# A change to a kernel

A Trainium2 kernel in raw Bass. Each change is traced through the code before it is run; then its result is given, and at the end why.

## The inputs

The reference program's inputs, by name, type and shape:

~~~text
x: float32 [16, 128, 256]
ctx_2048: float32 [16, 128, 256]
pos_BxS2: int32 [16, 128]
itok_BxS_4096_4607: int32 [16, 128]
L0_attn_wq: float32 [256, 256]
L0_attn_bq: float32 [256]
L0_attn_wk: float32 [256, 256]
L0_attn_bk: float32 [256]
L0_attn_wv: float32 [256, 256]
L0_attn_bv: float32 [256]
L0_attn_wo: float32 [256, 256]
L0_attn_bo: float32 [256]
L0_xattn_ssm_kernel: float32 [16, 256]
L0_xattn_D: float32 [16]
L0_ffn_gate_w: float32 [8, 256]
L0_ffn_w13: float32 [8, 512, 256]
L0_ffn_w2: float32 [8, 256, 256]
L0_ffn_sw1: float32 [256, 256]
L0_ffn_sw2: float32 [256, 256]
L0_ffn_sw3: float32 [256, 256]
L0_ffn_expert_bias: float32 [8]
L1_attn_Wq: float32 [256, 256]
L1_attn_Wk: float32 [256, 256]
L1_attn_Wv: float32 [256, 256]
L1_attn_Wo: float32 [256, 256]
L1_xattn_Wq: float32 [2048, 256]
L1_xattn_Wk: float32 [512, 256]
L1_xattn_Wv: float32 [512, 256]
L1_xattn_Wo: float32 [256, 2048]
L1_xattn_q_norm_w: float32 [128]
L1_xattn_k_norm_w: float32 [128]
L1_ffn_gate_w: float32 [16, 256]
L1_ffn_expert_gate_up: float32 [16, 352, 256]
L1_ffn_expert_down: float32 [16, 256, 176]
L1_ffn_shared_gate_up: float32 [1408, 256]
L1_ffn_shared_down: float32 [256, 704]
L1_ffn_shared_gate_vec: float32 [1, 256]
~~~

## The kernel

This version passes the check below. Parts that the changes do not touch are left out, as marked.

~~~python
from contextlib import ExitStack
import numpy as np
import concourse.bass as bass
from concourse import mybir
F32 = mybir.dt.float32
BF16 = mybir.dt.bfloat16
I32 = mybir.dt.int32
U32 = mybir.dt.uint32
ALU = mybir.AluOpType
ACT = mybir.ActivationFunctionType
AX = mybir.AxisListType
P = 128
NB = 16
D = 256
KC = D // P
NH = 16
LN_EPS = 1e-5
class Chain:
    def __init__(self, eng, sem, per, first=0):
        self.eng, self.sem, self.per, self.first = eng, sem, per, first
    def start(self, rnd):
        self.base, self.n = self.first + rnd * self.per, 0
    def link(self, ins):
        self.n += 1
        ins.then_inc(self.sem, 1)
        self.eng.wait_ge(self.sem, self.base + self.n)
    def end(self):
        assert self.n == self.per, (self.n, self.per)
class Loads:
# ... lines 30 to 39 left out
    def fetch(self, eng):
        for k, src in self.sources.items():
            eng.dma_start(self.tiles[k][:], src).then_inc(self.sem, 16)
# ... lines 43 to 58 left out
def rounds(eng, front, back):
    front(0)
    front(1)
    back(0)
    with eng.Fori(2, NB) as b:
        front(b)
        back(b - 1)
    back(NB - 1)
def periods(eng, period):
    def peeled(k):
        period(k, k % 2, lambda i: 0 <= k + i < NB)
    peeled(0)
    peeled(1)
    with eng.Fori(1, NB // 2 - 1) as j:
        for u in range(2):
            period(2 * j + u, u, lambda i: True)
    for k in range(NB - 2, NB + 2):
        peeled(k)
def each(eng, body, n=NB):
    body(0)
    with eng.Fori(1, n) as i:
        body(i)
def stage_semaphores(nc, ctx, prefix):
# ... lines 82 to 90 left out
def count(value):
    return max(value, 0) if isinstance(value, int) else value
def bcast(ap, n):
    return ap.unsqueeze(2).to_broadcast([ap.shape[0], ap.shape[1], n])
def layer_norm_stats(nc, link, r, stats, mv, ve, fence):
    link(nc.vector.bn_stats(stats[:, :], r))
    nc.vector.sem_inc(fence, 1)
    link(nc.vector.bn_aggr(mv[:, :], stats[:, :]))
    return nc.vector.tensor_scalar(ve[:, :], mv[:, 1:2], LN_EPS, None, ALU.add)
class ZeroRows:
# ... lines 101 to 104 left out
    def fetch(self, eng):
        for i in range(self.n):
            eng.dma_start(self.dram[i], self.rows).then_inc(self.sem, 16)
class Sorted:
# ... lines 109 to 122 left out
    def mark(self, nc, link, iota, idxf):
# ... lines 124 to 126 left out
        with nc.allow_low_precision(reason="the sums are 0 or 1"):
            link(nc.vector.tensor_reduce(self.mask[:, 4:4 + NB, :], self.oh.rearrange("p k b e -> p b e k"), AX.X, ALU.add))
# ... lines 129 to 137 left out
    def place(self, nc, link, ps_rank, ps_count):
        E, K, cum = self.E, self.K, self.cum
        link(nc.vector.tensor_scalar(self.tiles[:], ps_count, 1.0 / P, (P - 1) / P - (P - 1) / (2 * P), ALU.mult, ALU.add))
        link(nc.vector.tensor_scalar(cum[0][:, 8:8 + E], self.tiles[:], NEAREST, NEAREST, ALU.add, ALU.subtract))
# ... lines 142 to 144 left out
        link(nc.vector.tensor_tensor(self.base[:], self.upto, self.tiles[:], ALU.subtract))
# ... lines 146 to 149 left out
        link(nc.vector.tensor_reduce(self.slot.rearrange("p k b -> p (k b)"), self.slots.rearrange("p k b e -> p (k b) e"), AX.X, ALU.add))
        return nc.vector.tensor_copy(self.slot_u[:], self.slot[:])
    def experts(self, nc, link, number):
# ... lines 153 to 155 left out
        link(nc.vector.tensor_reduce(self.expf[:], self.past[:], AX.X, ALU.add))
# ... lines 157 to 161 left out
def mx_scales(nc, link, v, amax, scale, inv):
    link(nc.vector.tensor_reduce(amax, v, AX.X, ALU.max, apply_absolute_value=True))
# ... lines 164 to 166 left out
def mx_round(nc, link, v, m):
# ... lines 168 to 171 left out
    return nc.vector.tensor_tensor(v, v, m, ALU.subtract)
WG, WROWS, BL = 12, 4, 32
def attention_stage(nc, g, name, w, biases, causal, to_conv, ahead, mxw=None):
    HD = D // NH
    X, ident = g["X"], g["ident"]
    with ExitStack() as ctx:
        sb = lambda n, s, dt=F32: ctx.enter_context(nc.sbuf_tensor(f"{name}_{n}", s, dt))
        sem = stage_semaphores(nc, ctx, name)
# ... lines 180 to 186 stand in the diff
        kM = sb("kM", [P, KC, 2, P])
        vz = [sb(f"vz_{u}", [P, NH, 2 * HD]) for u in range(2)]
        if causal:
# ... lines 190 to 193 left out
        probT = sb("probT", [P, NH, P])
        rec, spread, one = sb("rec", [P, NH]), sb("spread", [P, NH, HD]), sb("one", [P, 1])
        recT = sb("recT", [P, KC, P])
        oT = sb("oT", [P, KC, P])
        res = sb("res", [P, D])
        if to_conv:
            xn = sb("xn", [P, D])
        stats, mv, ve, rstd = sb("stats", [P, 6]), sb("mv", [P, 2]), sb("ve", [P, 1]), sb("rstd", [P, 1])
        ps_s = ps("ps_s", [P, 4, 4, P])
        ps_qk = ps("ps_qk", [P, 2, KC, P])
        ps_xv = ps("ps_xv", [P, 2, D])
        ps_pT = ps("ps_pT", [P, 4, P])
        pT_bank = (ps_pT, ps_qk.rearrange("p i c s -> p (i c) s"))
        ps_o = ps("ps_o", [P, 2, KC, P])
        ps_y = ps_o.rearrange("p a c s -> p a (c s)")
# ... lines 209 to 213 left out
        rec_ready, spread_ready, rT_done, rT_in, y_done, y_read = sem("rec_ready"), sem("spread_ready"), sem("rT_done"), sem("rT_in"), sem("y_done"), sem("y_read")
        ve_ready, rstd_ready, xn_ready, x_out = sem("ve_ready"), sem("rstd_ready"), sem("xn_ready"), sem("x_out")
        nT_done, nT_in, zeros_set = sem("nT_done"), sem("nT_in"), sem("zeros_set")
        dback, fence = sem("dve_back"), sem("fence")
        PG = NH // 4
        GROUPS = (0, 2, 1, 3)
        if mxw:
            mx_dram, mxq = mxw
            NBL = WROWS * D // BL
            wv = [sb(f"wv{u}", [P, NBL, BL]) for u in range(2)]
            wm, wamax = sb("wm", [P, NBL, BL]), sb("wamax", [P, NBL])
            wscale, winv = ([sb(f"{n}{u}", [P, NBL]) for u in range(2)] for n in ("wscale", "winv"))
# ... lines 226 to 228 left out
        with nc.Block() as block:
            @block.sync
            def _(sp):
                def row(b):
                    sp.wait_ge(xT_done, b)
                    sp.dma_start(xs[:], X[:, b, :]).then_inc(xs_in, 16)
                def weights(i, u):
                    if not isinstance(i, int):
# ... lines 237 to 239 left out
                if mxw:
# ... lines 241 to 245 left out
                    with sp.Fori(1, WG // 2) as j:
# ... lines 247 to 256 left out
            def _(pe):
                pe.wait_ge(w.sem, w.total)
                pe.wait_ge(zeros_set, 1)
                def x_transposed(b):
                    pe.wait_ge(xs_in, 16 * b + 16)
                    pe.wait_ge(v_in, b)
                    for c in range(KC):
                        m = nc.tensor.transpose(ps_xv[:, 0, c * P:(c + 1) * P], xs[:, c * P:(c + 1) * P], ident[:])
# ... lines 265 to 294 left out
                def probs_transposed(b, i):
# ... lines 296 to 298 left out
                    for e in range(4):
                        m = nc.tensor.transpose(pT_bank[i % 2][:, e, :], prob[:, 4 * GROUPS[i] + e, :], ident[:])
                    m.then_inc(pT_done, 1)
# ... lines 302 to 311 stand in the diff
                            h = 8 * c + 2 * t + e
                            m = nc.tensor.matmul(ps_o[32 * t:32 * t + 32, 0, c, :], vz[u][:, h, :], probT[:, h, :],
                                                 start=e == 0, stop=e == 1)
                    if c == KC - 1:
# ... lines 316 to 332 stand in the diff
                def period(k, u, has):
                    if has(0):
                        scores(k)
                    if has(1):
                        x_transposed(k + 1)
# ... lines 338 to 346 stand in the diff
                    if has(1):
                        project(k + 1)
                    if has(-1):
                        values(k - 1, 1 - u, 1)
                        sums_transposed(k - 1)
                    if has(1):
# ... lines 353 to 358 stand in the diff
                periods(pe, period)
            @block.scalar
            def _(act):
                act.wait_ge(w.sem, w.total)
                if biases:
                    act.wait_ge(zeros_set, 1)
# ... lines 365 to 368 left out
                def queries(b):
                    act.wait_ge(qk_done, b + 1)
                    act.wait_ge(s_done, b)
                    for c in range(KC):
                        if biases:
                            m = nc.scalar.activation(qT[:, c, :], ps_qk[:, 0, c, :], ACT.Identity, bias=bqs[:, c:c + 1],
# ... lines 375 to 393 left out
                def sums_in(b):
                    act.wait_ge(rT_done, b + 1)
                    act.wait_ge(o_ready, b)
                    nc.scalar.copy(recT[:], ps_o[:, 1]).then_inc(rT_in, 1)
                def result_in(b):
                    act.wait_ge(nT_done, b + 1)
                    nc.scalar.copy(g["QT"][:, :, :, b], ps_o[:, 1]).then_inc(nT_in, 1)
                def period(k, u, has):
                    if has(1):
                        x_in(k + 1)
# ... lines 404 to 412 stand in the diff
                        exps(k, u, 0)
                        exps(k, u, 1)
                    if has(1):
                        queries(k + 1)
                    if has(-1):
                        sums_in(k - 1)
# ... lines 419 to 424 stand in the diff
            @block.vector
            def _(dve):
                dve.wait_ge(w.sem, w.total)
                if causal:
# ... lines 429 to 439 stand in the diff
                    dve.wait_ge(s_done, b)
                    for c in range(KC):
                        for e in range(2):
                            if biases:
# ... lines 444 to 449 left out
                def values_in(b, u):
# ... lines 451 to 456 left out
                    if biases:
# ... lines 458 to 461 left out
                def row_max(b):
                    dve.wait_ge(s_done, b + 1)
                    for i in range(2):
                        nc.vector.tensor_reduce(nmax[:, 2 * i:2 * i + 2], ps_s[:, 2 * i:2 * i + 2], AX.X, ALU.max,
# ... lines 466 to 470 left out
                def divide(b):
                    dve.wait_ge(pv_done, b + 1)
                    dve.wait_ge(rT_in, b + 1)
                    dve.wait_ge(y_done, b)
                    nc.vector.tensor_tensor(oT[:], ps_o[:, 0], recT[:], ALU.mult).then_inc(o_ready, 1)
# ... lines 476 to 486 stand in the diff
                    if to_conv:
                        dve.wait_ge(nT_done, b)
                        nc.vector.tensor_scalar(xn[:], res[:], mv[:, 0:1], rstd[:, 0:1], ALU.subtract,
                                                ALU.mult).then_inc(xn_ready, 1)
                    nc.vector.tensor_scalar(X[:, b, :], res[:], mv[:, 0:1], rstd[:, 0:1], ALU.subtract,
                                            ALU.mult).then_inc(x_out, 1)
                    dve.wait_ge(x_out, b + 1)
                    cb.end()
                if mxw:
                    cw = Chain(dve, dmx, 6)
# ... lines 497 to 500 left out
                def weights_rounded(i, u):
                    dve.wait_ge(wscaled, i + 1)
                    mx_round(nc, cw.link, wv[u][:], wm[:]).then_inc(wrounded, 1)
                    dve.wait_ge(wrounded, i + 1)
                    cw.end()
                def period(k, u, has):
                    quantise = mxw and not isinstance(k, int)
                    if has(-1):
                        reciprocals(k - 1, 1 - u)
                    if has(0):
                        row_max(k)
                    if quantise:
# ... lines 513 to 516 left out
                        divide(k - 1)
                    if has(1):
                        values_in(k + 1, 1 - u)
                    if quantise:
                        weights_rounded(k - 2, u)
                    if has(-1):
                        result(k - 1)
                keys(0)
                values_in(0, 0)
                periods(dve, period)
            @block.gpsimd
            def _(pool):
                def spread_reciprocals(b):
                    pool.wait_ge(rec_ready, b + 1)
                    pool.wait_ge(rT_done, b)
                    nc.gpsimd.tensor_tensor(spread[:], bcast(rec[:, :], HD), one[:, :].unsqueeze(2).to_broadcast([P, NH, HD]),
# ... lines 533 to 535 left out
                    nc.gpsimd.tensor_tensor(wv[u][:], wv[u][:], bcast(winv[u][:, :], BL), ALU.mult).then_inc(wscaled, 1)
                def weights_out(i, u):
                    pool.wait_ge(wrounded, i + 1)
                    nc.gpsimd.tensor_tensor(mxq[:, bass.ds(i, 1), :].rearrange("p a (n k) -> p (a n) k", k=BL), wv[u][:],
                                            bcast(wscale[u][:, :], BL), ALU.mult).then_inc(wq_ready, 1)
                def period(k, u, has):
                    quantise = mxw and not isinstance(k, int)
                    if has(-1):
                        spread_reciprocals(k - 1)
                    if quantise:
                        weights_scaled(k - 2, u)
                        weights_out(k - 2, u)
                    if has(-1):
                        pool.wait_ge(ve_ready, k)
                        nc.gpsimd.tensor_tensor(rstd[:, 0:1], ve[:, 0:1], g["mhalf"][:, 0:1], ALU.pow).then_inc(rstd_ready, 1)
                periods(pool, period)
def conv_stage(nc, g, w):
    H, I = 16, 8
    N = I * I * NB
    X, ident, QT = g["X"], g["ident"], g["QT"]
    with ExitStack() as ctx:
        sb = lambda n, s, dt=F32: ctx.enter_context(nc.sbuf_tensor(f"conv_{n}", s, dt))
# ... lines 558 to 564 left out
        os_, res, mv, ve, rstd = ([sb(f"{n}{u}", shape) for u in range(2)] for n, shape in (
            ("os", [P, KC, P]), ("res", [P, D]), ("mv", [P, 2]), ("ve", [P, 1]), ("rstd", [P, 1])))
# ... lines 567 to 570 left out
        kv_ready, y_done, y_read, out_ready = sem("kv_ready"), sem("y_done"), sem("y_read"), sem("out_ready")
# ... lines 572 to 574 left out
        with nc.Block() as block:
            @block.gpsimd
            def _(pool):
# ... lines 578 to 588 left out
                def row(b, u):
                    pool.wait_ge(ve_ready, b + 1)
                    pool.wait_ge(x_out, count(b - 1))
                    nc.gpsimd.tensor_tensor(rstd[u][:, 0:1], ve[u][:, 0:1], g["mhalf"][:, 0:1], ALU.pow).then_inc(rstd_ready, 1)
                rounds2(pool, row, nothing)
            @block.tensor
            def _(pe):
                def head_pair(k):
                    h = 2 * k
                    for u in range(2):
# ... lines 599 to 601 left out
                        pe.wait_ge(y_read, count(2 * (h + u) - 2))
# ... lines 603 to 609 left out
                pe.wait_ge(y_read, 2 * H)
                def row(b, u):
                    pe.wait_ge(os_in, b + 1)
                    pe.wait_ge(res_in, count(b - 1))
                    for c in range(KC):
                        m = nc.tensor.transpose(yT[u][:, c * P:(c + 1) * P], os_[u][:, c, :], ident[:])
# ... lines 616 to 632 left out
            def _(dve):
                dve.wait_ge(w.sem, w.total)
                cr = Chain(dve, chain, 2)
# ... lines 636 to 640 left out
                def head_pair(k, ahead=True):
                    for u in range(2):
                        h = 2 * k + u
                        dve.wait_ge(y_done, h + 1)
                        for c in range(KC):
                            q = QT[:, c, bass.ds(h * I, I), :].unsqueeze(2).to_broadcast([P, I, I, NB])
                            dve.wait_ge(out_ready, count(2 * h + c - 1))
                            nc.vector.tensor_tensor(prod[c][:], y[u][:, c], q, ALU.mult).then_inc(y_read, 1)
                        if ahead:
                            diagonal(h + 2, u)
                        for c in range(KC):
                            dve.wait_ge(y_read, 2 * h + c + 1)
                            nc.vector.tensor_reduce(outT[:, c, bass.ds(h * I, I), :], prod[c].rearrange("p i j b -> p j b i"),
                                                    AX.X, ALU.add).then_inc(out_ready, 1)
# ... lines 655 to 658 left out
                def front(b, u):
                    cr.start(b)
                    dve.wait_ge(oT_done, b + 1)
                    nc.vector.tensor_tensor(res[u][:], yT[u], X[:, b, :], ALU.add).then_inc(res_in, 1)
                    dve.wait_ge(res_in, b + 1)
                    dve.wait_ge(rstd_ready, count(b - 1))
                    layer_norm_stats(nc, cr.link, res[u][:], stats, mv[u], ve[u], fence).then_inc(ve_ready, 1)
                    cr.end()
                def back(b, u):
                    dve.wait_ge(rstd_ready, b + 1)
                    nc.vector.tensor_scalar(X[:, b, :], res[u][:], mv[u][:, 0:1], rstd[u][:, 0:1], ALU.subtract,
# ... lines 670 to 675 left out
def prepare_stage(nc, g, q, w13q, w2q, pos_dram, cos_t, sin_t, ahead):
    E = 8
    HF, N = RHD // 2, NB * 2
    with ExitStack() as ctx:
        sb = lambda n, s, dt=F32: ctx.enter_context(nc.sbuf_tensor(f"pr_{n}", s, dt))
# ... lines 681 to 686 left out
        with nc.Block() as block:
# ... lines 688 to 709 left out
            def _(dve):
                dve.wait_ge(loaded, 32)
                ch = Chain(dve, steps, 2 + 2 * 6 + 1)
# ... lines 713 to 715 left out
                for i, (quarter, shift) in enumerate(((0.0, 0.0), (0.25, np.pi / 2))):
                    ch.link(nc.vector.tensor_scalar(turns[:], ang[:], 1 / (2 * np.pi), quarter, ALU.mult, ALU.add))
                    ch.link(nc.vector.tensor_scalar(turns[:], turns[:], NEAREST, NEAREST, ALU.add, ALU.subtract))
# ... lines 719 to 728 left out
            def _(act):
                def pair(k):
                    for u in range(2):
                        i = 2 * k + u
                        act.wait_ge(t_done, i + 1)
                        if isinstance(k, int) and k >= E // 2:
# ... lines 735 to 747 left out
def mx_limits(nc, link, v, amax, least, most):
    link(nc.vector.tensor_reduce(amax, v, AX.X, ALU.max, apply_absolute_value=True))
# ... lines 750 to 759 left out
def sparse_mx_stage(nc, g, w, w13q, w2q, zeroed, xbuf, ybuf, ahead):
# ... lines 761 to 765 left out
    X, ident, ident_b = g["X"], g["ident"], g["ident_b"]
    with ExitStack() as ctx:
        sb = lambda n, s, dt=F32: ctx.enter_context(nc.sbuf_tensor(f"mx_{n}", s, dt))
        bank = [ctx.enter_context(nc.psum_tensor(f"mx_bank{i}", [P, 512], F32)) for i in (0, 1, 4, 5, 6, 7)]
# ... lines 770 to 791 left out
        stats, mv, ve, rstd = sb("stats", [P, 6]), sb("mv", [P, NB, 2]), sb("ve", [P, NB]), sb("rstd", [P, NB])
# ... lines 793 to 800 left out
        ps_y = [bank[2 + u].rearrange("p (t d) -> p t d", t=2) for u in range(2)]
# ... lines 802 to 813 left out
        sums, ve_ready, rstd_ready, x_out, dback, fence = (
            sem("sums"), sem("ve_ready"), sem("rstd_ready"), sem("x_out"), sem("dve_back"), sem("fence"))
        blocks = lambda a: a.rearrange("p t (n k) -> p (t n) k", k=MXBL)
        def groups(period, eng, lead, lag):
            def peeled(k):
                period(k // 2, k % 2, lambda i: 0 <= k + i < G)
            for k in range(-lead, 4):
                peeled(k)
            with eng.Fori(2, G // 2 - 1) as j:
                for u in range(2):
                    period(j, u, lambda i: True)
            for k in range(G - 2, G + lag):
                peeled(k)
        with nc.Block() as block:
            @block.sync
            def _(sp):
# ... lines 830 to 832 left out
                def period(j, u, has):
                    k = 2 * j + u
                    if has(0):
                        if not isinstance(k, int) or k >= 2:
# ... lines 837 to 842 left out
                groups(period, sp, 0, 2)
            @block.tensor
            def _(pe):
                pe.wait_ge(w.sem, w.total)
                def rows_transposed(i):
                    pe.wait_ge(qT_in, count(i - 1))
                    for r in range(QROWS):
                        for c in range(KC):
                            m = nc.tensor.transpose(ps_r[i % 2][:, r, c, :], X[:, QROWS * i + r, c * P:(c + 1) * P], ident[:])
# ... lines 852 to 863 left out
                def shared_transposed(r):
                    pe.wait_ge(sh_ready, r + 1)
                    for c in range(F // P):
                        m = nc.tensor.transpose(ps_t[:, c, :], sh[r % 2][:, c * P:(c + 1) * P], ident[:])
# ... lines 868 to 908 left out
                def group_down(k, e):
                    pe.wait_ge(qh_in, k + 1)
                    for t in range(T):
                        if t % 2 == 0:
                            pe.wait_ge(y_in, count(2 * (k - 1) + t // 2 + 1))
                        for c in range(F // P):
                            m = nc.tensor.matmul(ps_y[t // 2][:, t % 2, :], hqT[k % 2][:, t, c, :],
# ... lines 916 to 945 left out
            def _(act):
# ... lines 947 to 959 left out
                def weighted(i):
                    act.wait_ge(topn_ready, 1)
                    act.wait_ge(xq_ready, count(i - 1))
                    for r in range(QROWS):
                        b = QROWS * i + r
                        for k in range(K):
                            m = nc.scalar.activation(xv[i % 2][:, r, k, :], X[:, b, :], ACT.Copy, scale=topn[:, k, b:b + 1])
                    m.then_inc(xv_ready, 1)
                def period(j, u, has):
# ... lines 969 to 980 left out
                    if has(-1):
# ... lines 982 to 985 left out
                        for i in range(2):
# ... lines 987 to 989 left out
                            nc.scalar.copy(ysb[1 - u][:, 2 * i:2 * i + 2, :], ps_y[i]).then_inc(y_in, 1)
# ... lines 991 to 997 left out
                groups(period, act, 1, 1)
# ... lines 999 to 1004 left out
            def _(dve):
                ch = Chain(dve, steps, 11 + order.links())
# ... lines 1007 to 1022 left out
                ch.link(nc.vector.tensor_reduce(top.rearrange("p k b -> p (k b)"), order.slots.rearrange("p k b e -> p (k b) e"), AX.X, ALU.add))
# ... lines 1024 to 1031 left out
                cx = Chain(dve, dx, 8)
                def quantise(i):
# ... lines 1034 to 1040 left out
                    cx.link(nc.vector.tensor_tensor(v, v, m, ALU.subtract))
# ... lines 1042 to 1047 left out
                def accumulate(r):
                    dve.wait_ge(sy_done, r + 1)
                    nc.vector.tensor_tensor(acc[:, r, :], ps_sy, X[:, r, :], ALU.add).then_inc(acc_ready, 1)
                ch_ = Chain(dve, dh, 4)
                cc = Chain(dve, dc, 1)
                def period(j, u, has):
# ... lines 1054 to 1073 left out
                cb = Chain(dve, dback, 2 * NB)
                def combine(b):
# ... lines 1076 to 1080 left out
                    layer_norm_stats(nc, cb.link, acc[:, b, :], stats, mv[:, b, :], ve[:, b:b + 1], fence).then_inc(ve_ready, 1)
                def normalise(b):
                    dve.wait_ge(rstd_ready, b + 1)
                    nc.vector.tensor_scalar(X[:, b, :], acc[:, b, :], mv[:, b, 0:1], rstd[:, b:b + 1], ALU.subtract,
                                            ALU.mult).then_inc(x_out, 1)
                for i in range(NPAIR):
                    shared_hidden(i)
                    quantise(i)
# ... lines 1089 to 1092 left out
                groups(period, dve, 0, 1)
                cb.start(0)
# ... lines 1095 to 1109 left out
                cb.end()
                dve.wait_ge(x_out, NB)
            @block.gpsimd
            def _(pool):
# ... lines 1114 to 1121 left out
                def period(j, u, has):
                    k = 2 * j + u
                    if has(0):
# ... lines 1125 to 1127 left out
                        nc.gpsimd.tensor_tensor(hv[u][:], hv[u][:], hm[u][:], ALU.subtract).then_inc(hr_ready, 1)
                groups(period, pool, 0, 0)
# ... lines 1130 to 1139 left out
                for b in range(NB):
                    pool.wait_ge(ve_ready, b + 1)
                    nc.gpsimd.tensor_tensor(rstd[:, b:b + 1], ve[:, b:b + 1], g["mhalf"][:, 0:1], ALU.pow).then_inc(rstd_ready, 1)
# ... lines 1143 to 1146 left out
def rounds2(eng, front, back):
# ... lines 1148 to 1150 left out
    with eng.Fori(1, NB // 2) as k:
# ... lines 1152 to 1156 left out
def woven(eng, slot, n=8):
# ... lines 1158 to 1161 left out
    with eng.Fori(0, NB // 2 - 1) as k:
# ... lines 1163 to 1165 left out
def cross_stage(nc, g, w, ctx_rows, cos_t, sin_t, ahead):
    H, KH, HD, HF = 16, 4, RHD, RHD // 2
    REP, NG, NT, NP_ = H // KH, KH, 2, H // 2
    EPS, SCALE = 1e-6, float(np.float32(1.0) / np.sqrt(np.float32(HD)))
    X, ident = g["X"], g["ident"]
    with ExitStack() as ctx:
        sb = lambda n, s, dt=F32: ctx.enter_context(nc.sbuf_tensor(f"x_{n}", s, dt))
        ps = lambda n, s, dt=F32: ctx.enter_context(nc.psum_tensor(f"x_{n}", s, dt))
# ... lines 1174 to 1190 left out
        res = sb("res", [P, D])
        stats, mv, ve, rstd = sb("stats", [P, 6]), sb("mv", [P, 2]), sb("ve", [P, 1]), sb("rstd", [P, 1])
# ... lines 1193 to 1195 left out
        ps_y = ps_p.rearrange("p t e s -> p (t e s)")[:, 0:D]
        ps_o = ps("o", [P, REP, P])
        QBANK = (2, 3, 0, 1)
        sem = stage_semaphores(nc, ctx, "x")
        S = {n: sem(n) for n in (
            "xs_in", "cT_in", "xT_done", "xT_in", "k_done", "v_done", "v_in", "q_done", "ksq_ready", "qsq_ready",
            "k_parts", "k_mean", "q_parts", "k_ready", "kT_done", "kT_in", "q_ready", "qT_done", "qT_in", "q_mean", "rq_ready", "rs_ready",
            "tabs_ready", "s_done", "nb_ready", "exp_ready", "p_ready", "pT_done", "pT_in", "pv_done", "oT_in", "y_done", "y_read",
            "ve_ready", "rstd_ready", "x_out", "fence", "max_ready", "dve_back", "pool_front", "ns_ready", "rsum_ready")}
        with nc.Block() as block:
            @block.sync
            def _(sp):
                def row(b):
                    sp.wait_ge(S["xT_done"], b)
                    sp.dma_start(xs[:], X[:, b, :]).then_inc(S["xs_in"], 16)
                    sp.wait_ge(S["v_done"], 2 * b)
                    sp.dma_start(cT[:], ctx_rows[b] if isinstance(b, int) else
# ... lines 1213 to 1217 left out
            def _(pe):
# ... lines 1219 to 1224 left out
                def keys_transposed(b, i):
                    pe.wait_ge(S["k_ready"], NT * b + i + 1)
                    for h in range(KH):
                        m = nc.tensor.transpose(F[i][:, h, :], kr[i][:, h, :], ident[:])
# ... lines 1229 to 1231 left out
                def queries_transposed(b, j):
                    pe.wait_ge(S["q_ready"], NG * b + j + 1)
                    for h in range(REP):
                        m = nc.tensor.transpose(F[QBANK[j]][:, h, :], qr[:, j, h, :], ident[:])
                    m.then_inc(S["qT_done"], 1)
                def front(b, u, i):
                    if i == 0:
                        pe.wait_ge(S["xs_in"], 16 * b + 16)
                        pe.wait_ge(S["qT_in"], NG * b)
                        for c in range(KC):
                            m = nc.tensor.transpose(F[0][:, c, :], xs[:, c * P:(c + 1) * P], ident[:])
# ... lines 1243 to 1270 left out
                def probs_transposed(b, i):
                    pe.wait_ge(S["p_ready"], NP_ * b + i + 1)
                    pe.wait_ge(S["pT_in"], NP_ * b + i)
                    if i == 0:
                        pe.wait_ge(S["y_read"], b)
                    for e in range(2):
                        for kt in range(NT):
                            m = nc.tensor.transpose(ps_p[:, kt, e, :], prob[i % 2][:, e, kt * P:(kt + 1) * P], ident[:])
                    m.then_inc(S["pT_done"], 1)
                def values(b, u, j):
                    pe.wait_ge(S["pT_in"], NP_ * b + 2 * j + 2)
                    pe.wait_ge(S["oT_in"], NG * b + j)
                    for kt in range(NT):
                        m = nc.tensor.matmul(ps_o.rearrange("p r d -> p (r d)"), v[u][:, kt, j * HD:(j + 1) * HD],
                                             pT[j % 2][:, kt].rearrange("p r s -> p (r s)"), start=kt == 0, stop=kt == NT - 1)
                    m.then_inc(S["pv_done"], 1)
                def output(b):
                    for h in range(H):
                        if h % REP == 0:
                            pe.wait_ge(S["oT_in"], NG * b + h // REP + 1)
                        m = nc.tensor.matmul(ps_y, oT[:, h, :], wo[:, h, :], start=h == 0, stop=h == H - 1)
# ... lines 1292 to 1312 left out
            def _(act):
# ... lines 1314 to 1356 left out
                def values_in(b, j):
# ... lines 1358 to 1360 left out
                    nc.scalar.copy(oT[:, REP * j:REP * (j + 1), :], ps_o[:]).then_inc(S["oT_in"], 1)
# ... lines 1362 to 1381 left out
            def _(dve):
# ... lines 1383 to 1385 left out
                cb = Chain(dve, S["dve_back"], 2)
                def own_part(bank, which, own_, ss, sq):
                    nc.vector.tensor_reduce(ss, sq, AX.X, ALU.add)
# ... lines 1389 to 1433 left out
                def row_max(b, u, i):
# ... lines 1435 to 1438 left out
                    nc.vector.tensor_reduce(mx[:, hs], ps_s[i % 2][:], AX.X, ALU.max).then_inc(S["max_ready"], 1)
# ... lines 1440 to 1449 left out
                def take_output(b):
                    dve.wait_ge(S["y_done"], b + 1)
                    nc.vector.tensor_tensor(res[:], ps_y, X[:, b, :], ALU.add).then_inc(S["y_read"], 1)
                def result(b):
                    cb.start(b)
                    dve.wait_ge(S["y_read"], b + 1)
                    layer_norm_stats(nc, cb.link, res[:], stats, mv, ve, S["fence"]).then_inc(S["ve_ready"], 1)
                    cb.end()
                    dve.wait_ge(S["rstd_ready"], b + 1)
                    nc.vector.tensor_scalar(X[:, b, :], res[:], mv[:, 0:1], rstd[:, 0:1], ALU.subtract,
                                            ALU.mult).then_inc(S["x_out"], 1)
                    dve.wait_ge(S["x_out"], b + 1)
                def slot(b, u, i, has):
# ... lines 1463 to 1468 left out
                    if i == 0 and has(-1):
                        result(b - 1)
# ... lines 1471 to 1483 left out
                result(NB - 1)
            @block.gpsimd
            def _(pool):
                cp = Chain(pool, S["pool_front"], NT)
# ... lines 1488 to 1516 left out
                def deviation(b):
                    pool.wait_ge(S["ve_ready"], b + 1)
                    nc.gpsimd.tensor_tensor(rstd[:, 0:1], ve[:, 0:1], g["mhalf"][:, 0:1], ALU.pow).then_inc(S["rstd_ready"], 1)
# ... lines 1520 to 1533 left out
def sparse_moe_stage(nc, g, w_sh, w_ex, zeroed, xbuf, ybuf, out):
# ... lines 1535 to 1539 left out
    X, ident = g["X"], g["ident"]
    with ExitStack() as ctx:
        sb = lambda n, s, dt=F32: ctx.enter_context(nc.sbuf_tensor(f"m_{n}", s, dt))
        bank = [ctx.enter_context(nc.psum_tensor(f"m_bank{i}", [P, 512], F32)) for i in range(8)]
# ... lines 1544 to 1556 left out
        stats, mv, ve, rstd = sb("stats", [P, 2, 6]), sb("mv", [P, NB, 2]), sb("ve", [P, NB]), sb("rstd", [P, NB])
# ... lines 1558 to 1564 left out
        ps_y = [bank[6 + u][:, 0:D] for u in range(2)]
# ... lines 1566 to 1573 left out
        hT_done, hT_in, y_done, y_read = sem("hT_done"), sem("hT_in"), sem("y_done"), sem("y_read")
        got_in = [sem(f"got_in{i}") for i in range(DEPTH)]
        sums = [sem(f"sums{u}") for u in range(2)]
        ve_ready, rstd_ready, x_out, dback, fence, stored = (
            sem("ve_ready"), sem("rstd_ready"), sem("x_out"), sem("dve_back"), sem("fence"), sem("stored"))
        def tile_periods(eng, period, lead, lag):
            def peeled(k):
                period(k // 2, k % 2, lambda i: 0 <= k + i < TILES)
            lo, hi = 4, (TILES - 4) // 2
            for k in range(-lead, lo):
                peeled(k)
            with eng.Fori(lo // 2, hi) as j:
                for u in range(2):
                    period(j, u, lambda i: True)
            for k in range(2 * hi, TILES + lag):
                peeled(k)
        with nc.Block() as block:
            @block.sync
            def _(sp):
                w_ex.fetch(sp)
                sp.wait_ge(scattered, 16 * RK * NB)
                def load(j, u, has):
                    k = 2 * j + u
                    if has(0):
                        if not isinstance(k, int) or k >= 2:
                            sp.wait_ge(xT_done, k - 1)
                        sp.dma_start(xs[u][:], xbuf[bass.ds(k * P, P), :]).then_inc(xs_in[u], 16)
                    if has(-4):
                        sp.wait_ge(y_read, k - 3)
                        sp.dma_start(ybuf[bass.ds((k - 4) * P, P), :], ysb[u][:]).then_inc(y_stored[u], 16)
                tile_periods(sp, load, 0, 4)
                for b in range(NB):
                    sp.wait_ge(x_out, b + 1)
                    sp.dma_start(out[b], X[:, b, :]).then_inc(stored, 16)
                sp.wait_ge(stored, 16 * NB)
            @block.tensor
            def _(pe):
                pe.wait_ge(w_sh.sem, w_sh.total)
                def rows_transposed(i):
                    pe.wait_ge(qT_in, count(i - 1))
                    for r in range(QROWS):
                        for c in range(KC):
                            m = nc.tensor.transpose(ps_q[i % 2][:, r, c, :], X[:, QROWS * i + r, c * P:(c + 1) * P], ident[:])
# ... lines 1617 to 1631 left out
                def shared_transposed(r, u):
                    pe.wait_ge(hs_ready, SE * r + (3 if u == 0 else SE))
                    pe.wait_ge(sT_in, count(2 * (r - 1) + u + 1))
                    for i in range(4 * u, min(4 * u + 4, NCH)):
                        n = LASTK if i == NCH - 1 else P
                        m = nc.tensor.transpose(ps_t[u][0:n, i % 4, :], hs[r % 2][:, i * P:i * P + n], ident[:])
                    m.then_inc(sT_done, 1)
                def shared_down(r, u):
# ... lines 1640 to 1642 left out
                    for i in range(4 * u, min(4 * u + 4, NCH)):
                        n = LASTK if i == NCH - 1 else P
                        m = nc.tensor.matmul(ps_y[0], hTs[0:n, i, :], wsd[0:n, i, :], start=i == 0, stop=i == NCH - 1)
# ... lines 1646 to 1658 left out
                def tokens_transposed(k):
# ... lines 1660 to 1662 left out
                    for c in range(KC):
                        m = nc.tensor.transpose(ps_x[u][:, c, :], xs[u][:, c * P:(c + 1) * P], ident[:])
                    m.then_inc(xT_done, 1)
                def hidden_transposed(k):
# ... lines 1667 to 1669 left out
                    for i in range(2):
                        m = nc.tensor.transpose(ps_t[u][0:FH, i, :], h[u][:, i * FH:(i + 1) * FH], ident[:])
# ... lines 1672 to 1680 left out
                def tile_down(k, e):
                    u = k % 2
                    pe.wait_ge(hT_in, k + 1)
                    pe.wait_ge(y_read, count(k - 1))
                    for i in range(2):
                        m = nc.tensor.matmul(ps_y[u], hT[u][:, i, :], wed[:, bass.ds(e, 1), i, :].rearrange("p a d -> p (a d)"),
# ... lines 1687 to 1717 left out
                pe.wait_ge(y_read, TILES)
# ... lines 1719 to 1769 left out
            def _(dve):
                ch = Chain(dve, steps, 11 + order.links())
# ... lines 1772 to 1774 left out
                ch.link(nc.vector.tensor_reduce(mx[:], ps_l[:, :, 0:RE], AX.X, ALU.max))
                nc.vector.tensor_tensor(lg[:], ps_l[:, :, 0:RE], bcast(mx[:, :], RE), ALU.subtract).then_inc(lg_ready, 1)
                dve.wait_ge(exp_ready, 1)
                ch.link(nc.vector.tensor_reduce(tops[:], pr[:], AX.X, ALU.add))
# ... lines 1779 to 1807 left out
                def tile_period(j, u, has):
# ... lines 1809 to 1814 left out
                    if has(-1):
# ... lines 1816 to 1818 left out
                        nc.vector.tensor_copy(ysb[1 - u][:], ps_y[1 - u]).then_inc(y_read, 1)
                cb = Chain(dve, dback, 2 * NB)
                cb.start(0)
                def combine(i):
# ... lines 1823 to 1833 left out
                    for u in range(2):
                        b = 2 * i + u
                        dve.wait_ge(sums[u], RK * (i + 1))
                        layer_norm_stats(nc, cb.link, acc[:, b, :], stats[:, u, :], mv[:, b, :], ve[:, b:b + 1], fence).then_inc(ve_ready, 1)
# ... lines 1838 to 1863 left out
            def _(pool):
                pool.wait_ge(slots_ready, 1)
                pool.wait_ge(zeroed.sem, zeroed.total)
                for k in range(RK):
                    for b in range(NB):
                        nc.gpsimd.indirect_dma_start(xbuf, bass.IndirectOffsetOnAxis(ap=slot_u[:, k, b:b + 1], axis=0),
                                                     X[:, b, :], None).then_inc(scattered, 16)
# ... lines 1871 to 1876 left out
                def deviation(b):
                    pool.wait_ge(ve_ready, b + 1)
                    nc.gpsimd.tensor_tensor(rstd[:, b:b + 1], ve[:, b:b + 1], g["mhalf"][:, 0:1], ALU.pow).then_inc(rstd_ready, 1)
# ... lines 1880 to 1888 left out
def build(nc, t, out):
    with ExitStack() as ctx:
        g = {}
        sb = lambda n, s, dt=F32: ctx.enter_context(nc.sbuf_tensor(n, s, dt))
# ... lines 1893 to 1898 left out
        started, stored = ctx.enter_context(nc.semaphore("started")), ctx.enter_context(nc.semaphore("stored"))
# ... lines 1900 to 1904 left out
        with ExitStack() as part:
# ... lines 1906 to 1914 left out
            g["QT"] = part.enter_context(nc.sbuf_tensor("QT", [P, KC, P, NB], F32))
            with nc.Block() as block:
                @block.sync
                def _(sp):
                    sp.dma_start(g["X"][:], t["x"].rearrange("b s d -> s b d")).then_inc(started, 16)
# ... lines 1920 to 1926 left out
                def _(dve):
# ... lines 1928 to 1931 left out
                    nc.vector.tensor_copy(g["ident_b"][:], g["ident"][:]).then_inc(stored, 1)
# ... lines 1933 to 1939 left out
        first = ctx.enter_context(ExitStack())
# ... lines 1941 to 2021 left out
~~~

## The check

Each version is built for the chip and then run in the instruction-level simulator with its race detector on. The run must end, and the outputs must be finite and agree with the reference within bounds. A version can fail by a data race, a semaphore race, a deadlock, NaN or inf, wrong values, a read of memory that it has not written, or a refusal by the build. The simulator fills memory that was never written with NaN and refuses most reads of bytes that still belong to an earlier tile.

## Change 1, to the kernel above

~~~diff
--- before.py
+++ after.py
@@ -180,7 +180,7 @@
         ps = lambda n, s: ctx.enter_context(nc.psum_tensor(f"{name}_{n}", s, F32))
         if biases:
             bqk, bv, bo = w["bqk"], w["bv"], w["bo"]
-            bqs = sb("bqs", [P, KC])
+            bqs, ones_row = sb("bqs", [P, KC]), sb("ones_row", [1, P])
         xs = sb("xs", [P, D])
         xT = sb("xT", [P, KC, P])
         qT = sb("qT", [P, KC, P])
@@ -302,10 +302,7 @@
                 def values(b, u, c):
                     if c == 0:
                         pe.wait_ge(v_in, b + 1)
-                        if to_conv:
-                            pe.wait_ge(nT_in, b)
-                        else:
-                            pe.wait_ge(y_read, b)
+                        pe.wait_ge(y_read, b)
                     pe.wait_ge(pT_in, b * PG + 3 + c)
                     for e in range(2):
                         for t in range(4):
@@ -316,17 +313,22 @@
                         m.then_inc(pv_done, 1)
                 def sums_transposed(b):
                     pe.wait_ge(spread_ready, b + 1)
+                    if to_conv:
+                        pe.wait_ge(nT_in, count(b - 1))
                     for c in range(KC):
                         m = nc.tensor.transpose(ps_o[:, 1, c, :], spread[:, 8 * c:8 * c + 8, :].rearrange("p h d -> p (h d)"), ident[:])
                     m.then_inc(rT_done, 1)
                 def output(b):
                     pe.wait_ge(o_ready, b + 1)
+                    if biases:
+                        nc.tensor.matmul(ps_y[:, 0, :], ones_row[0:1, :], bo[0:1, :], start=True, stop=False)
                     for c in range(KC):
                         m = nc.tensor.matmul(ps_y[:, 0, :], oT[:, c, :], w["wo"][:, c, :],
-                                             start=c == 0, stop=c == KC - 1)
+                                             start=c == 0 and not biases, stop=c == KC - 1)
                     m.then_inc(y_done, 1)
                 def result_transposed(b):
                     pe.wait_ge(xn_ready, b + 1)
+                    pe.wait_ge(rT_in, min(b + 2, NB) if isinstance(b, int) else b + 2)
                     for c in range(KC):
                         m = nc.tensor.transpose(ps_o[:, 1, c, :], xn[:, c * P:(c + 1) * P], ident[:])
                     m.then_inc(nT_done, 1)
@@ -338,9 +340,6 @@
                     if has(-1):
                         probs_transposed(k - 1, 0)
                         probs_transposed(k - 1, 1)
-                    if has(-2) and to_conv:
-                        result_transposed(k - 2)
-                    if has(-1):
                         probs_transposed(k - 1, 2)
                         probs_transposed(k - 1, 3)
                         values(k - 1, 1 - u, 0)
@@ -353,6 +352,8 @@
                         project_values(k + 1)
                     if has(-1):
                         output(k - 1)
+                    if has(-2) and to_conv:
+                        result_transposed(k - 2)
                 x_transposed(0)
                 project(0)
                 project_values(0)
@@ -404,9 +405,6 @@
                     if has(-1):
                         probs_in(k - 1, 0)
                         probs_in(k - 1, 1)
-                    if has(-2) and to_conv:
-                        result_in(k - 2)
-                    if has(-1):
                         probs_in(k - 1, 2)
                         probs_in(k - 1, 3)
                     if has(0):
@@ -419,6 +417,8 @@
                     if has(0):
                         exps(k, u, 2)
                         exps(k, u, 3)
+                    if has(-2) and to_conv:
+                        result_in(k - 2)
                 x_in(0)
                 queries(0)
                 periods(act, period)
@@ -429,11 +429,12 @@
                     nc.vector.tensor_copy(mask[:], g["causal"][:, :].unsqueeze(1).to_broadcast([P, 4, P]))
                 if biases:
                     nc.vector.tensor_scalar(bqs[:], bqk[:, 0, :], float(HD) ** -0.5, None, ALU.mult)
+                    nc.vector.memset(ones_row[:], 1.0)
                 nc.vector.memset(one[:], 1.0)
                 nc.vector.memset(vz[0][:], 0.0)
                 nc.vector.memset(vz[1][:], 0.0).then_inc(zeros_set, 1)
                 dve.wait_ge(zeros_set, 1)
-                cb = Chain(dve, dback, 3 if biases else 2)
+                cb = Chain(dve, dback, 2)
                 def keys(b):
                     dve.wait_ge(qk_done, b + 1)
                     dve.wait_ge(q_in, b + 1)
@@ -476,11 +477,7 @@
                 def result(b):
                     cb.start(b)
                     dve.wait_ge(y_done, b + 1)
-                    m = nc.vector.tensor_tensor(res[:], ps_y[:, 0, :], X[:, b, :], ALU.add)
-                    if biases:
-                        cb.link(m)
-                        m = nc.vector.tensor_tensor(res[:], res[:], bo[:], ALU.add)
-                    m.then_inc(y_read, 1)
+                    nc.vector.tensor_tensor(res[:], ps_y[:, 0, :], X[:, b, :], ALU.add).then_inc(y_read, 1)
                     dve.wait_ge(y_read, b + 1)
                     layer_norm_stats(nc, cb.link, res[:], stats, mv, ve, fence).then_inc(ve_ready, 1)
                     dve.wait_ge(rstd_ready, b + 1)
~~~

### Trace

1. The diff, hunk by hunk.
- Hunk 1: adds `ones_row`, SBUF [1, P], beside `bqs` when `biases`.
- Hunk 2: `values` waits `y_read >= b` in every variant; the `nT_in >= b` wait of `to_conv` goes.
- Hunk 3: `sums_transposed` gains `nT_in >= count(b - 1)`; `output` gains a K=1 bias matmul into `ps_y[:, 0, :]`; `result_transposed` gains a wait on `rT_in`.
- Hunks 4 and 5: PE's `result_transposed(k - 2)` moves from between the probability transposes to after `output(k - 1)`.
- Hunks 6 and 7: ACT's `result_in(k - 2)` moves to the end of the period.
- Hunk 8: `ones_row` gets a memset; the `cb` chain always has 2 links.
- Hunk 9: the DVE bias add goes; the `ps_y` read increments `y_read` directly.

2. `ones_row`: who writes it before PE reads it? `nc.vector.memset(ones_row[:], 1.0)` stands before the `vz[1]` memset that increments `zeros_set`, and PE starts with `pe.wait_ge(zeros_set, 1)`. VectorE's queue is FIFO, so the row is set by then. PE also waits for `w.sem`, which covers `bo`.

3. Is the bias matmul legal, and is its sum right? The stationary `ones_row[0:1, :]` is [1, 128], the moving `bo[0:1, :]` is [1, 256], and the output is [128, 256] fp32, 1 KiB inside one bank. The old DVE add used `bo[:]` against `res[:]` [P, D], so row 0 has D values on partition 0. Each output row receives 1.0 * bo. The flags are `start=True` on the bias and `start=c == 0 and not biases` afterwards, so the two `wo` matmuls accumulate. Without biases the start falls on c = 0 as before. Arithmetic closes.

4. Chain count: `layer_norm_stats` links `bn_stats` and `bn_aggr`, which is 2. With the bias link gone, `Chain(dve, dback, 2)` agrees with `cb.end()` in both variants.

5. Can the new waits be met? `result_transposed(b)` wants `rT_in >= b + 2`. It runs in period k = b + 2, and ACT's `sums_in(k - 1)` raises `rT_in` to k in the same period.
- k = 2, b = 0: value 2, after `sums_in(1)`.
- k = 7, b = 5: value 7, after `sums_in(6)`.
- k = 16, b = 14: min(16, 16) = 16, after `sums_in(15)`.
- k = 17, b = 15: min(17, 16) = 16, already there.

`sums_transposed(k - 1)` wants `nT_in >= k - 2`, which `result_in(k - 3)` gave at the end of ACT period k - 1; for k = 1 and 2 the wait is 0. `sums_in` precedes `result_in` on ACT and needs no `nT_done`, so no cycle shows there. DVE `result(k - 1)` waits `nT_done >= k - 1` before `xn`, and PE's `result_transposed(k - 2)` gives it after `xn_ready >= k - 1`, from DVE period k - 1. No deadlock is visible.

6. The bytes of `ps_o[:, 1]`: does the moved transpose overwrite unread sums? The new `rT_in` wait puts the write for b = k - 2 after ACT's `nc.scalar.copy(recT[:], ps_o[:, 1])` for k - 1. In the other direction `nT_in >= b - 1` holds `sums_transposed(b)` until `result_in(b - 2)` has read, the newest result transposed by then. Byte overlap in half 1 closes.

7. The bank is another question. `ps_o` is [P, 2, KC, P] fp32: 2 * 2 * 128 * 4 = 2048 bytes, exactly one bank. `ps_y` is a view of it, so `ps_y[:, 0, :]` is half 0 and the result transpose writes half 1 of the same bank, across all four quadrants. The Trainium skill's PSUM page says two engines on one bank and quadrant at once collide even at disjoint columns, and asks for guards by bank.

8. Which DVE accesses of this bank can stand beside the moved transpose? Take k = 2.
- PE: `output(1)` completes and increments `y_done` to 2. Next on PE is `result_transposed(0)`, waiting `xn_ready >= 1` and `rT_in >= 2`.
- `rT_in` = 2 was needed already: `divide(1)` waits `rT_in >= 2` and then gives `o_ready` = 2, for which `output(1)` waited.
- `xn_ready` = 1 comes from DVE `result(0)` in period 1, earlier in DVE's order than `divide(1)`, so it too is there.
- PE therefore goes straight from the last output matmul to the two transposes into `ps_o[:, 1]`.
- DVE `result(1)`: `dve.wait_ge(y_done, 2)`, then `tensor_tensor(res[:], ps_y[:, 0, :], X[:, b, :], ALU.add)` reads that bank, and only then gives `y_read` = 2.

9. Does anything order the two? The transpose has no wait on `y_read >= 2`. The DVE read has no wait on `nT_done >= 1` ahead of it; `dve.wait_ge(nT_done, b)` stands later, before `xn`. The common predecessor is `output(1)`, which releases both. PE may write the bank while DVE reads it. The middle trip k = 7 gives the same pair: `result_transposed(5)` against `result(6)` after `y_done` = 7. At k = 17 there is no `output(16)`, but `result_transposed(15)` waits for `xn_ready >= 16`, which follows the last read, so that one trip is ordered.

10. Was it ordered before? The old place was ahead of `values(k - 1, ...)` and `output(k - 1)`. The latest `ps_y` read possible then was that of `result(k - 2)`, which precedes `xn_ready >= k - 1`; `result(k - 1)` could not start until a later `output`. So the move opens the hole. The kernel elsewhere guards by bank too: `keys` has `dve.wait_ge(q_in, b + 1)` beside `qk_done`, although ACT's queries read `ps_qk[:, 0]`, and `x_transposed` waits `v_in` before writing the other half of `ps_xv`.

11. A second pair: ACT's `result_in(k - 2)` waits only `nT_done >= k - 1` and reads `ps_o[:, 1]`, while DVE `result(k - 1)` may still be reading `ps_y[:, 0, :]`. Reads by two engines collide as well, by the same page.

12. `values(b, ., 0)` without its `nT_in` wait: it needs `pT_in >= 4b + 3`, given by ACT's `probs_in(b, 2)` in period b + 1, which queues behind `result_in(b - 2)` of period b. ScalarE is FIFO, so this write follows that read; `y_read >= b` covers DVE. This removal closes.

13. Weighing: bias arithmetic, counts and semaphore progress hold. The call that sets `to_conv` is left out, yet `g["QT"]` is allocated and the conv stage reads it, so the variant is in use. The forecast is a race on the `ps_o` bank, between PE's transpose of result k - 2 and DVE's read of output k - 1, first possible at k = 2. The ACT and DVE reads of step 11 rank second. The remaining doubt is whether disjoint halves of a bank are reported.

Verdict before the run: it fails with a data race (chance of passing: 10 in 100).

### Result

The version failed with a data race.

~~~text
PsumBankConflict: PSUM bank conflict (core 0): DVE READ(a0_ps_o) and the earlier PE WRITE(a0_ps_o) both use PSUM bank 7, partitions 0-31, and nothing orders them: the earlier instruction is PE instruction #160 and engine DVE is only synchronized with PE instructions through #158.
Prior Instruction I-438 :  PE Matmult out=[dt.float32@a0_ps_o_set+384:[[512, 128], [1, 128]]] in=[dt.float32@ident_set:[[128, 128], [1, 128]], dt.float32@a0_xn_set+128:[[256, 128], [1, 128]]] start_tensor_calc=True stop_tensor_calc=True is_transpose=True tile_size=(128, 128) tile_position=(0, 0)  update:S[a0_nT_done]++1
Current Instruction I-1230 : DVE TensorTensor out=[dt.float32@a0_res_set:[[256, 128], [1, 256]]] in=[dt.float32@a0_ps_o_set:[[512, 128], [1, 256]], dt.float32@X_set:R[DVE_tmp_1235][[4096, 128], [1, 256]]] op=AluOpType.add  update:S[a0_y_read]++1
~~~

## Trying a fix

Step 9 found this fault. PE #160, the c = 1 transpose from `a0_xn` to `a0_ps_o+384`, is `result_transposed`; DVE I-1230 is the `ps_y` read in `result`. Synchronization through #158 fits `y_done` from `output`. The transpose must wait for that read's `y_read`, which also closes step 11's pair.

~~~diff
--- before.py
+++ after.py
@@ -330,4 +330,5 @@
                     pe.wait_ge(xn_ready, b + 1)
                     pe.wait_ge(rT_in, min(b + 2, NB) if isinstance(b, int) else b + 2)
+                    pe.wait_ge(y_read, min(b + 2, NB) if isinstance(b, int) else b + 2)
                     for c in range(KC):
                         m = nc.tensor.transpose(ps_o[:, 1, c, :], xn[:, c * P:(c + 1) * P], ident[:])
~~~

In period k the transpose waits for `y_read >= k`, capped at 16. DVE gives that count after `output(k - 1)` and before its own wait on `nT_done`, so no cycle forms. The next `y_read` increment needs a later `output`, so the wait is not raced. ACT's read then follows DVE's through `nT_done`. The moved transpose and the bias matmul stay. The remaining risk is a hidden fault in left-out lines. Chance of passing: 88 in 100.

The patched version failed with a data race.

~~~text
PsumBankConflict: PSUM bank conflict (core 0): PE WRITE(a0_ps_o) and the earlier Activation READ(a0_ps_o) both use PSUM bank 7, partitions 0-31, and nothing orders them: the earlier instruction is Activation instruction #406 and engine PE is only synchronized with Activation instructions through #405. Two engines may not access one 2048-byte PSUM bank within the same 32-partition quadrant at the same time, reads included and whether or not their bytes overlap (here partitions 0-127 on Activation and 0-127 on PE): the bank is one single-ported RAM per partition and the hardware does not arbitrate. On trn2 the NEFF runs to completion and NRT reports TRAINIUM_NC_ERROR_TYPE_PSUM_COLLISION (NRT_EXEC_COMPLETED_WITH_ERR, code 1004), a colliding read can return corrupted data and a colliding Activation or DVE write is mostly dropped; measured for every pairing of a PE write, an Activation read or write and a DVE read or write in one block, clean across quadrants and across banks. Order the two with a semaphore wait, or put them on different banks. (neuron-cc's scheduler fences such pairs, in
~~~

### A second try, on top of the first

The DVE pair no longer shows; this fault, which it hid, is separate, and the first patch left it open. Activation #406 reads `a0_ps_o`, PE writes it later and is synchronized only through #405. In ACT period 16 no `exps` run, so `sums_in(15)` is directly followed by `result_in(14)`; these fit #405 and #406. In PE period 17, `has(-1)` is false: no `values` and no `sums_transposed` stand ahead of `result_transposed(15)`. Its waits `xn_ready >= 16`, `rT_in >= 16` and `y_read >= 16` reach `sums_in(15)`, not the next read. Earlier periods are ordered by the `pT_in` wait of step 12, absent here. The move to the period's end set it off. A repair needs `nT_in >= b` in `result_transposed(b)`, the count `result_in(b - 1)` gives.

~~~diff
--- before.py
+++ after.py
@@ -329,4 +329,5 @@
                 def result_transposed(b):
                     pe.wait_ge(xn_ready, b + 1)
+                    pe.wait_ge(nT_in, b)
                     pe.wait_ge(rT_in, min(b + 2, NB) if isinstance(b, int) else b + 2)
                     pe.wait_ge(y_read, min(b + 2, NB) if isinstance(b, int) else b + 2)
~~~

At period 17 PE waits for `nT_in >= 15`, which `result_in(14)` gives after its read; that read needs only `nT_done >= 15` from PE period 16, so nothing cycles. In earlier periods the count is already implied, and for b = 0 it is 0. The increment after the counted ones needs this transpose first, so the semaphore is not raced. The other writes of `ps_o` keep their waits. A later fault in another variant remains possible. Chance of passing: 90 in 100.

The patched version passed the check.

Both added waits close real holes: `y_read` orders DVE's read, and `nT_in` orders ACT's copy at the tail. The patch cures both faults in the check; it was not run on a chip. It gives up overlap of the transpose with DVE's read of the output. The kept `rT_in` wait is implied by `y_read`. The first try's remaining risk, "a hidden fault in left-out lines", was wrong: the second fault lay in printed lines.

## Why change 1 failed

The Trainium skill's PSUM page decides both faults: two engines on one bank and quadrant at once collide, disjoint columns included. Before the change, each transpose of a result stood ahead of the next `output`, so the DVE read beside it was already over. The tail was protected too: `values(15)` waited for `nT_in >= 15`, one period before `result_transposed(15)`. With the transpose moved behind `values`, that wait could not stay there; the one in `sums_transposed` asks for one less and has no turn in the last period. There the two accesses share bytes as well as the bank. A chip would be harmed when the accesses of either pair overlap in time, and in the second pair also when the transpose of result 15 runs before the copy of result 14.

The trace in hindsight. Steps 8 and 9 decided the first fault, and its message settles the doubt of step 13: disjoint halves of a bank are reported.

Step 6 is false where it says "Byte overlap in half 1 closes". It guards the sums against the transpose, and the result copy against `sums_transposed`, but not the copy of result 14 against the transpose of result 15. Step 9 rightly calls k = 17 ordered for DVE's read; it did not test that trip against ACT, and the second fault lay there.

Step 11's pair was named by no message; the patched version orders it through `y_read` and then `nT_done`. Step 12 tested the removed `nT_in` wait only for the writes of `values`, and rests there on the left-out body of `probs_in` for the `pT_in` increments. Its "This removal closes" is false for the kernel as a whole: the wait in `values(15)` had also ordered the transpose of result 15 behind the copy of result 14.

To carry over. When an access to a PSUM bank is moved, or a wait ahead of one is removed, check that waits and queue order together place it before or after every other engine's access to the same bank and 32-partition quadrant, whichever bytes are touched. Check the later accesses that leaned on a removed wait as well, and repeat the check in the peeled last periods, where the calls whose waits ordered the middle trips are missing.
